# A change to a kernel

A Trainium2 kernel in raw Bass. Each change is traced through the code before it is run; then its result is given, and at the end why.

## The inputs

From the reference program:

~~~python
kernel_name = 'mk_gnn_resnorm_d2_gnn_r8_33d477'
~~~

The reference program's inputs, by name, type and shape:

~~~text
x: float32 [384, 1024]
src: int32 [6528]
dst: int32 [6528]
edge_type_5: int32 [6528]
edge_type_8: int32 [6528]
L0_gnn_edge_type_weights: float32 [4]
L0_gnn_wq: float32 [1024, 1024]
L0_gnn_bq: float32 [1024]
L0_gnn_wk: float32 [1024, 1024]
L0_gnn_bk: float32 [1024]
L0_gnn_wv: float32 [1024, 1024]
L0_gnn_bv: float32 [1024]
L0_gnn_wiq: float32 [1024, 1024]
L0_gnn_biq: float32 [1024]
L0_gnn_wik: float32 [1024, 1024]
L0_gnn_bik: float32 [1024]
L0_gnn_wiv: float32 [1024, 1024]
L0_gnn_biv: float32 [1024]
L0_gnn_wo: float32 [1024, 1024]
L0_gnn_bo: float32 [1024]
L1_gnn_weight: float32 [8, 1024, 1024]
L1_gnn_root: float32 [1024, 1024]
L1_gnn_bias: float32 [1024]
L1_gnn_w_gate: float32 [2048, 1024]
L1_gnn_b_gate: float32 [1024]
~~~

## The kernel

This version passes the check below. Parts that the changes do not touch are left out, as marked.

~~~python
import concourse.bass as bass
from concourse import mybir
from contextlib import ExitStack
F32 = mybir.dt.float32
F32R = mybir.dt.float32r
BF16 = mybir.dt.bfloat16
F16 = mybir.dt.float16
I32 = mybir.dt.int32
ALU = mybir.AluOpType
ACT = mybir.ActivationFunctionType
AX = mybir.AxisListType
P = 128
N = 384
NT = N // P
D = 1024
KT = D // P
H = 16
DH = D // H
E = 6528
EC = E // P
R = 8
EPS = 1e-5
HALF = 512
UNIT = KT * P
# ... lines 25 to 30 stand in the diff
U_GX = U_REL + R * KT
U_GU = U_GX + KT
UNITS = U_GU + KT
XC = 4
KEY_PIECES = KT - RING
OH = 3
# ... lines 37 to 44 left out
def build(nc, x_nat, x_t, edges, keys_src, keys_dst, type_w, bias_f, bo, bias, b_gate, weights, out):
    ctx = ExitStack()
    with ctx:
# ... lines 48 to 50 left out
        def region(size):
            at = place[0]
            place[0] += (size + 31) // 32 * 32
            return at
        def sb(name, cols, dt, at=None, parts=P):
            size = cols * (2 if dt in (BF16, F16) else 4)
            if at is None:
                at = region(size)
            return nc.alloc_sbuf_tensor_at(name, [parts, cols], dt, offset=at)
        raw = sb("raw", RING * UNIT, F32)
        w_hi = sb("w_hi", RING * UNIT, F32R)
        w_lo = sb("w_lo", RING * UNIT, F32R)
        ACTS = KT * N
        z1 = region(2 * 3 * ACTS * 4)
        z1b = z1 + 3 * ACTS * 4
        z2 = region(4 * ACTS * 4)
        onehots = region(2 * OH * N * 2)
        z3 = region(2 * ACTS * 4)
        t1_hi = sb("t1_hi", 3 * ACTS, F32R, z1)
        t1_lo = sb("t1_lo", 3 * ACTS, F32R, z1b)
        erow_at = z1b + (3 * ACTS - 16 * P) * 4
# ... lines 72 to 78 stand in the diff
        pt_hi = sb("pt_hi", 2 * NT * N, F32R, z1 + 2 * NT * N * 4)
        pt_lo = sb("pt_lo", 2 * NT * N, F32R, z1 + 4 * NT * N * 4)
        o_hi = sb("o_hi", ACTS, F32R, z1b + ACTS * 4)
        o_lo = sb("o_lo", ACTS, F32R, z1b + 2 * ACTS * 4)
        a_cnt = sb("a_cnt", R * NT * N, F32, z1)
        a_lo = sb("a_lo", R * NT * N, F32R, z1)
        x1h_hi = sb("x1h_hi", ACTS, F32R, z1b)
        x1h_lo = sb("x1h_lo", ACTS, F32R, z1b + ACTS * 4)
        rcount = sb("rcount", R * N, F32, z1b + 2 * ACTS * 4)
        u_nat = sb("u_nat", ACTS, F32, z1)
        gated = sb("gated", ACTS, F32, z1 + ACTS * 4)
        fixed = sb("fixed", ACTS, F32, z1 + 2 * ACTS * 4)
        digits = sb("digits", NT * N, I32, z1b + NT * N * 4)
# ... lines 92 to 100 left out
        ut_hi = sb("ut_hi", ACTS, F32R, z2)
        ut_lo = sb("ut_lo", ACTS, F32R, z2 + ACTS * 4)
        result = sb("result", ACTS, F32, z2 + 2 * ACTS * 4)
        mean_hi = sb("mean_hi", 2 * N, F32R, z2 + 3 * ACTS * 4)
        mean_lo = sb("mean_lo", 2 * N, F32R, z2 + 3 * ACTS * 4 + 2 * N * 4)
        x1 = sb("x1", ACTS, F32, z2 + 3 * ACTS * 4)
        xt_hi = sb("xt_hi", ACTS, F32R, z3)
        xt_lo = sb("xt_lo", ACTS, F32R, z3 + ACTS * 4)
        v2_hi = sb("v2_hi", ACTS, F32R, z3)
        v2_lo = sb("v2_lo", ACTS, F32R, z3 + ACTS * 4)
# ... lines 111 to 118 left out
        digits_raw = sb("digits_raw", NT * N, I32, mask_at)
# ... lines 120 to 125 left out
        ident = sb("ident", P, F32)
# ... lines 127 to 133 left out
        w_code = sb("w_code", EC, F32)
# ... lines 135 to 140 left out
        bias_col = sb("bias_col", 6 * KT, F32)
# ... lines 142 to 145 left out
        stats = sb("stats", NT * 12, F32)
# ... lines 147 to 151 left out
        bank = [ctx.enter_context(nc.psum_tensor(f"bank{i}", [P, HALF], F32)) for i in range(8)]
        def sem(name):
            return ctx.enter_context(nc.semaphore(name))
        raw_loaded = [sem(f"raw_loaded{j}") for j in range(RING)]
        hi_split = sem("hi_split")
        lo_split = sem("lo_split")
        unit_done = sem("unit_done")
        x_loaded = [sem(f"x_loaded{c}") for c in range(XC)]
        small_loaded = sem("small_loaded")
        keys_loaded = [sem(f"keys_loaded{c}") for c in range(KEY_PIECES)]
        const_made = sem("const_made")
        x_hi = sem("x_hi")
# ... lines 164 to 170 stand in the diff
        oh_ready = sem("oh_ready")
        oh_used = sem("oh_used")
        digits_saved = sem("digits_saved")
        mask_read = sem("mask_read")
# ... lines 175 to 178 left out
        general = sem("general")
        hist_cast = sem("hist_cast")
        hist_decoded = sem("hist_decoded")
# ... lines 182 to 188 stand in the diff
        logit_made = sem("logit_made")
        negmax = sem("negmax")
        exp_done = sem("exp_done")
# ... lines 192 to 197 left out
        o_hi_made = sem("o_hi_made")
        o_ready = sem("o_ready")
# ... lines 200 to 227 left out
        u_turned = sem("u_turned")
        ut_hi_made = sem("ut_hi_made")
        ut_ready = sem("ut_ready")
        tanh_made = sem("tanh_made")
        z_summed = sem("z_summed")
        out_made = sem("out_made")
        stored = sem("stored")
        CODE0 = 4
# ... lines 236 to 242 stand in the diff
        def x1t_tile(x1t, t, half):
            return x1t[:, half * (ACTS // 2):(half + 1) * (ACTS // 2)]\
                .rearrange("p (k n) -> p k n", k=KT // 2)[:, :, t * P:(t + 1) * P]
        block = ctx.enter_context(nc.Block())
        @block.sync
        def _(sp):
            for c in range(XC):
                s = slice(c * ACTS // XC, (c + 1) * ACTS // XC)
                sp.dma_start(xt_raw[:, s], x_t[:, s]).then_inc(x_loaded[c], 16)
                if c == 0:
                    sp.dma_start(raw[:, 0:UNIT], weights[0]).then_inc(raw_loaded[0], 16)
            for j in range(1, RING):
                sp.dma_start(raw[:, j * UNIT:(j + 1) * UNIT], weights[j]).then_inc(raw_loaded[j], 16)
            sp.dma_start(bias_col[:, :], bias_f).then_inc(small_loaded, 16)
            sp.dma_start(erow_i[:, :], edges).then_inc(small_loaded, 16)
            sp.dma_start(tw[:, :], type_w.partition_broadcast(P)).then_inc(small_loaded, 16)
            def load(u, j):
                sp.wait_ge(lo_split, u - RING + 1)
# ... lines 261 to 271 left out
            sp.wait_ge(score_done, H * NT)
            sp.dma_start(x1[:, :], x_nat).then_inc(xres_loaded, 16)
            sp.wait_ge(logit_made, H * NT)
# ... lines 275 to 279 left out
            sp.dma_start(row_bias[:, :], bias.partition_broadcast(P)).then_inc(rb_loaded, 16)
# ... lines 281 to 285 left out
            for t in range(NT):
                sp.wait_ge(out_made, t + 1)
                sp.dma_start(out[t], result[:, t * D:(t + 1) * D]).then_inc(stored, 16)
            sp.wait_ge(stored, 16 * NT)
        @block.gpsimd
        def _(pool):
            g = nc.gpsimd
            g.memset(ident[:, :], 0.0).then_inc(const_made, 1)
# ... lines 294 to 298 left out
            g.affine_select(out=ident[:, :], in_=ident[:, :], compare_op=ALU.not_equal, fill=1.0, base=0,
                            pattern=[[-1, P]], channel_multiplier=1).then_inc(const_made, 1)
            g.affine_select(out=later[:, :], in_=ones[:, :], compare_op=ALU.is_gt, fill=0.0, base=0,
                            pattern=[[1, P]], channel_multiplier=-1).then_inc(const_made, 1)
            def split_lo(u, j):
# ... lines 304 to 310 stand in the diff
                b = h % 3
                pool.wait_ge(rsum, h + 1)
                for t in range(NT):
                    s = slice(t * N, (t + 1) * N)
                    r = sm[:, 12 * b + 9 + t:12 * b + 10 + t]
                    g.tensor_scalar(prob[b][:, s], prob[b][:, s], r, 1.0, ALU.mult, ALU.mult).then_inc(prob_ready, 1)
            with pool.Fori(U_WO // RING + 1, U_ROOT // RING) as i:
# ... lines 318 to 336 left out
        def _(act):
# ... lines 338 to 342 left out
            def split_unit(u):
                if u < UNITS:
                    if u >= RING:
                        act.wait_ge(unit_done, u - RING + 1)
                    split_hi(u, u % RING, u // RING)
            for c in range(XC):
                s = slice(c * ACTS // XC, (c + 1) * ACTS // XC)
                act.wait_ge(x_loaded[c], 16)
                a.activation(xt_hi[:, s], xt_raw[:, s], ACT.Copy).then_inc(x_hi, 1)
# ... lines 352 to 359 left out
            def split_next(first_round, j, lead=0):
                act.wait_ge(raw_loaded[j % RING], (first_round + (j - lead) // RING + 2) * 16)
                s = slice(j % RING * UNIT, (j % RING + 1) * UNIT)
                a.activation(w_hi[:, s], raw[:, s], ACT.Copy).then_inc(hi_split, 1)
            with act.Fori(0, 3) as i:
                for j in range(KT):
                    u = i * KT + j
                    act.wait_ge(unit_done, u + 1)
                    a.activation(t1_hi[:, bass.ds(u * N, N)], bank[j % RING][:, 0:N], ACT.Identity,
                                 bias=bias_col[:, bass.ds(u, 1)]).then_inc(f_hi, 1)
                    split_next(i * 2, j)
            with act.Fori(0, 2) as i:
                for j in range(KT):
                    u = i * KT + j
                    act.wait_ge(unit_done, u + U_F2 + 1)
# ... lines 375 to 392 stand in the diff
                if h >= 3:
                    act.wait_ge(p_turned, NT * (h - 2))
                for t in range(NT):
                    s = slice((h % 2 * NT + t) * N, (h % 2 * NT + t + 1) * N)
                    a.activation(prob[b][:, t * N:(t + 1) * N], logit[:, s], ACT.Exp, scale=SCORE_SCALE,
                                 bias=sm[:, 12 * b + 3 + t:12 * b + 4 + t],
                                 accum_out=sm[:, 12 * b + 6 + t:12 * b + 7 + t]).then_inc(exp_done, 1)
            def take_pt(h):
                b = h % 2
                for m in range(NT):
# ... lines 403 to 405 left out
                    s = slice((b * NT + m) * N, (b * NT + m + 1) * N)
                    a.activation(pt_hi[:, s], bank[4 + m][:, 0:N], ACT.Copy).then_inc(pt_hi_made, 1)
            def take_o(h):
# ... lines 409 to 419 stand in the diff
                    take_pt(i - 3)
                if i >= 4:
                    take_o(i - 4)
            for r in range(R):
                act.wait_ge(digit_cut, r + 1)
                b = r % DIGIT_SLOTS
                a.activation(a_hi[:, r * NT * N:(r + 1) * NT * N], one_digit[:, b * NT * N:(b + 1) * NT * N],
                             ACT.Copy, accum_out=digit_sum[:, r:r + 1]).then_inc(digit_taken, 1)
# ... lines 428 to 430 left out
            a.activation(ones_r[:, :], ones[:, :], ACT.Copy).then_inc(ones_made, 1)
            for u in range(U_ROOT, U_ROOT + RING - 1):
                split_unit(u)
            def take_x1t(t):
                for half in range(2):
                    act.wait_ge(x1_turned, 2 * t + half + 1)
                    a.activation(x1t_tile(x1t_hi, t, half), turned(t, half), ACT.Copy).then_inc(x1t_hi_made, 1)
# ... lines 438 to 440 left out
            with act.If(stands == 0):
                for n in range(2 * 4):
                    act.wait_ge(oh_used, OH + used_after(n))
                    for t in range(NT):
# ... lines 445 to 447 left out
                        a.activation(both_i[:, (m % 2) * N:(m % 2 + 1) * N], bank[(n % 2) * NT + t][:, 0:N],
                                     ACT.Copy).then_inc(hist_cast, 1)
                act.wait_ge(a_made, 1)
                a.activation(a_hi[:, :], a_cnt[:, :], ACT.Copy).then_inc(a_hi_made, 1)
            for r in range(R):
                act.wait_ge(cnt_summed, r + 1)
                a.activation(rcount[:, r * N:(r + 1) * N], bank[2 + r % CNT_BANKS][:, 0:N],
                             ACT.Copy).then_inc(cnt_taken, 1)
            for t in range(1, NT):
                take_x1t(t)
            for u in range(U_ROOT + RING - 1, U_REL + RING - 1):
                split_unit(u)
                if u == U_ROOT + RING:
                    a.activation(x1h_hi[:, :], x1[:, :], ACT.Copy).then_inc(x1h_hi_made, 1)
            def take_mean(n, k):
                act.wait_ge(mean_scaled, n + 1)
                act.wait_ge(unit_done, n + (U_REL - 1))
                b = k % 2
                a.activation(mean_hi[:, b * N:(b + 1) * N], bank[6 + b][:, 0:N],
                             ACT.Copy).then_inc(mean_hi_made, 1)
            with act.Fori(0, R) as r:
                for k in range(KT):
                    n = r * KT + k
                    take_mean(n, k)
                    act.wait_ge(unit_done, n + U_REL)
                    split_next(r * 2 + U_REL // RING, k + RING - 1, RING)
            act.wait_ge(unit_done, U_GX)
            split_unit(U_GX + RING - 1)
            for k in range(KT):
# ... lines 477 to 487 stand in the diff
            d = nc.vector
            chained = [0]
            def after(ins):
                chained[0] += 1
                ins.then_inc(dve, 1)
                v.wait_ge(dve, chained[0])
            d.memset(dup_junk[:, :], 0.0).then_inc(f_lo, RING)
            d.memset(sm[:, :], 0.0).then_inc(oh_used, OH)
            d.memset(rstd[:, :], 0.0).then_inc(mean_ready, 1)
            for c in range(XC):
# ... lines 498 to 503 stand in the diff
            d.tensor_copy(erow_f[:, 0:2 * P], erow_i[:, 0:2 * P]).then_inc(rows_cast, 1)
            d.tensor_copy(erow_f[:, 3 * P:4 * P], erow_i[:, 3 * P:4 * P]).then_inc(rows_cast, 1)
            after(d.tensor_scalar(erow_s[:, P:2 * P], erow_i[:, 2 * P:3 * P], 3, None, ALU.add))
            after(d.tensor_scalar(erow_s[:, 2 * P:3 * P], erow_s[:, P:2 * P], 3, None, ALU.bitwise_and))
            after(d.tensor_tensor(erow_s[:, P:2 * P], erow_s[:, 2 * P:3 * P], erow_s[:, 0:P], ALU.add))
# ... lines 509 to 513 left out
            d.tensor_scalar(tw2[:, :], tw2[:, :], 1.0, None, ALU.add).then_inc(tw_dve, 1)
# ... lines 515 to 526 left out
            def take_tile(u, j):
                v.wait_ge(f_hi, u + 1)
                d.scalar_tensor_tensor(t1_lo[:, bass.ds(u * N, N)], bank[j % RING][:, 0:N],
                                       bias_col[:, bass.ds(u, 1)], t1_hi[:, bass.ds(u * N, N)],
                                       ALU.add, ALU.subtract).then_inc(f_lo, 1)
# ... lines 532 to 543 left out
            def one_hots(c, n, slot, w, w_at):
                v.wait_ge(oh_used, n + 1)
                s = slice(slot * N, (slot + 1) * N)
                d.tensor_scalar(src_oh[:, s], iota16[:, :], cols[:, bass.ds(c + C_SRC, 1)], None,
                                ALU.is_equal).then_inc(oh_ready, 1)
                d.tensor_scalar(dst_oh[:, s], iota16[:, :], cols[:, bass.ds(c + C_DST, 1)],
                                w[:, bass.ds(c + w_at, 1)], ALU.is_equal, ALU.mult).then_inc(oh_ready, 1)
# ... lines 551 to 569 left out
            def take_tile2(u, j):
                v.wait_ge(f_hi, u + (U_F2 + 1))
                d.scalar_tensor_tensor(t2_lo[:, bass.ds(u * N, N)], bank[j % RING][:, 0:N],
                                       bias_col[:, bass.ds(u + U_F2, 1)],
                                       t2_hi[:, bass.ds(u * N, N)],
                                       ALU.add, ALU.subtract).then_inc(f_lo, 1)
            for j in range(KT):
                if j == 2:
                    v.wait_ge(oh_used, OH + EC)
# ... lines 579 to 606 stand in the diff
            after(d.tensor_scalar(m_kind[:, :], m_code[:, :], 3, None, ALU.bitwise_and))
            after(d.tensor_scalar(mask[:, :], m_code[:, :], 0.0, ABSENT, ALU.is_equal, ALU.mult))
            for kind in range(4):
                after(d.tensor_scalar(m_part[:, :], m_kind[:, :], float(kind), tw[:, kind:kind + 1],
                                      ALU.is_equal, ALU.mult))
                ins = d.tensor_tensor(mask[:, :], mask[:, :], m_part[:, :], ALU.add)
                if kind < 3:
                    after(ins)
                else:
                    ins.then_inc(mask_made, 1)
            v.wait_ge(mask_made, 1)
# ... lines 618 to 624 stand in the diff
                if h >= 2:
                    v.wait_ge(exp_done, NT * (h - 1))
                for t in range(NT):
                    m = h * NT + t
                    v.wait_ge(score_done, m + 1)
                    d.tensor_tensor_reduce(logit[:, (h % 2 * NT + t) * N:(h % 2 * NT + t + 1) * N],
                                           bank[m % 4][:, 0:N], mask[:, t * N:(t + 1) * N],
                                           1.0, ABSENT * 10, ALU.add, ALU.max,
                                           sm[:, 12 * b + t:12 * b + t + 1]).then_inc(logit_made, 1)
                v.wait_ge(logit_made, NT * (h + 1))
                d.tensor_scalar(sm[:, 12 * b + 3:12 * b + 6], sm[:, 12 * b:12 * b + 3], -SCORE_SCALE, None,
                                ALU.mult).then_inc(negmax, 1)
            def sums(h):
                b = h % 3
                v.wait_ge(exp_done, NT * (h + 1))
                d.reciprocal(sm[:, 12 * b + 9:12 * b + 12], sm[:, 12 * b + 6:12 * b + 9]).then_inc(rsum, 1)
            def take_pt_lo(h):
                b = h % 2
                for m in range(NT):
                    v.wait_ge(pt_hi_made, NT * h + m + 1)
                    s = slice((b * NT + m) * N, (b * NT + m + 1) * N)
                    d.tensor_tensor(pt_lo[:, s], bank[4 + m][:, 0:N], pt_hi[:, s],
                                    ALU.subtract).then_inc(pt_ready, 1)
            def take_o_lo(h):
# ... lines 649 to 663 stand in the diff
                    sums(i - 1)
                if 3 <= i < H + 3:
# ... lines 666 to 668 left out
            v.wait_ge(pv_done, H)
            for r in range(R):
# ... lines 671 to 673 left out
                d.tensor_scalar(one_digit[:, b * NT * N:(b + 1) * NT * N], digits[:, :], DIGIT_BITS * r,
# ... lines 675 to 678 left out
            for t in range(NT):
                ins = d.tensor_tensor(x1[:, t * D:(t + 1) * D], x1[:, t * D:(t + 1) * D], row_bias[:, :],
# ... lines 681 to 691 stand in the diff
            def apply_norm(t):
                v.wait_ge(rstd_made, t + 1)
                s = slice(t * D, (t + 1) * D)
                d.tensor_scalar(x1[:, s], x1[:, s], mv[:, 2 * t:2 * t + 1], rstd[:, t:t + 1],
                                ALU.subtract, ALU.mult).then_inc(x1_made, 1)
            def take_x1t_lo(t):
                for half in range(2):
                    v.wait_ge(x1t_hi_made, 2 * t + half + 1)
                    d.tensor_tensor(x1t_tile(x1t_lo, t, half), turned(t, half), x1t_tile(x1t_hi, t, half),
                                    ALU.subtract).then_inc(x1t_ready, 1)
            for t in range(NT):
                if t < NT - 1:
                    v.wait_ge(wo_summed, t + 1)
                else:
                    v.wait_ge(unit_done, U_ROOT)
                for half in range(2):
# ... lines 708 to 714 stand in the diff
                    d.tensor_scalar(counted[:, :], digit_total[:, :], float(E), None,
                                    ALU.is_equal).then_inc(counted_made, 1)
# ... lines 717 to 720 left out
            def general_counts():
                waited = [0]
                def then(ins):
                    waited[0] += 1
                    ins.then_inc(general, 1)
# ... lines 726 to 731 left out
                def decode(n):
                    half, p = divmod(n, 4)
                    for t in range(NT):
# ... lines 735 to 741 left out
                        for r, part in ((2 * p, low_i), (2 * p + 1, high_i)):
                            q = a_cnt[:, (r * NT + t) * N:(r * NT + t + 1) * N]
                            if half == 0:
                                ins = d.tensor_copy(q, part[:, :])
                            else:
                                ins = d.tensor_tensor(q, q, part[:, :], ALU.add)
                            then(ins)
                used = 2 * EC
                for n in range(8):
                    half, p = divmod(n, 4)
# ... lines 752 to 774 left out
            with v.Fori(0, R) as r:
                for k in range(KT):
# ... lines 777 to 782 left out
                    d.tensor_tensor(mean_lo[:, b * N:(b + 1) * N], bank[6 + b][:, 0:N],
                                    mean_hi[:, b * N:(b + 1) * N], ALU.subtract).then_inc(mean_ready, 1)
            v.wait_ge(rb_loaded, 16)
            for n in range(2 * NT):
                if n // 2 < NT - 1:
                    v.wait_ge(u_summed, n // 2 + 1)
                else:
                    v.wait_ge(unit_done, U_GX)
                s = slice(n * HALF, (n + 1) * HALF)
                d.tensor_tensor(u_nat[:, s], bank[n][:, :], row_bias[:, (n % 2) * HALF:(n % 2 + 1) * HALF],
                                ALU.add).then_inc(u_made, 1)
            for k in range(KT):
                v.wait_ge(ut_hi_made, k + 1)
                s = slice(k * N, (k + 1) * N)
                d.tensor_tensor(ut_lo[:, s], bank[6 + k % 2][:, 0:N], ut_hi[:, s],
                                ALU.subtract).then_inc(ut_ready, 1)
            v.wait_ge(unit_done, U_GX)
            after(d.tensor_tensor(x1[:, :], x1h_hi[:, :], x1h_lo[:, :], ALU.add))
            v.wait_ge(bg_loaded, 16)
            for t in range(NT):
                s = slice(t * D, (t + 1) * D)
                v.wait_ge(tanh_made, t + 1)
                after(d.tensor_tensor(gated[:, s], gated[:, s], x1[:, s], ALU.subtract))
# ... lines 806 to 818 stand in the diff
        @block.tensor
        def _(pe):
            mm = nc.tensor.matmul
            def three(dst, l_hi, l_lo, r_hi, r_lo, start, stop):
# ... lines 823 to 831 stand in the diff
                    m = bass.ds(at + k * N, N)
                    last = three(bank[j % RING][:, 0:N], w_hi[:, w], w_lo[:, w], src_hi[:, m], src_lo[:, m],
                                 k == 0, k == KT - 1)
                last.then_inc(unit_done, 1)
            pe.wait_ge(f_lo, 1)
            f_unit(0, 0, xt_hi, xt_lo, 0, piecewise=True)
            pe.wait_ge(rows_cast, 4)
            pe.wait_ge(const_made, 7)
            for n in range(4):
                nc.tensor.transpose(bank[7][:, n * EC:(n + 1) * EC], erow_f[:, n * P:(n + 1) * P],
                                    ident[0:EC, 0:EC]).then_inc(cols_turned, 1)
            for j in range(1, KT):
                pe.wait_ge(f_lo, j + 1)
                f_unit(j, j, xt_hi, xt_lo, 0)
            def chunk(n, slot, start, stop, first=4):
                pe.wait_ge(oh_ready, (n + 1) * 2)
                m = slice(slot * N, (slot + 1) * N)
                for t in range(NT):
                    last = mm(bank[first + t][:, 0:N], src_oh[:, slot * N + t * P:slot * N + (t + 1) * P],
                              dst_oh[:, m], start=start, stop=stop)
                last.then_inc(oh_used, 1)
            for j in range(RING):
                pe.wait_ge(f_lo, KT + j + 1)
# ... lines 855 to 857 left out
            with pe.Fori(1, 2 * KT // RING) as i:
                for j in range(RING):
                    pe.wait_ge(f_lo, i * RING + (KT + j + 1))
                    f_unit(i * RING + (KT + j), j, xt_hi, xt_lo, 0)
                    for c in range(OH):
                        chunk(i * (RING * OH) + (j * OH + c), c, False, False)
# ... lines 864 to 910 stand in the diff
                    three(bank[m % 4][:, 0:N], t2_hi[q, sq], t2_lo[q, sq], t2_hi[q, sk], t2_lo[q, sk],
                          True, True).then_inc(score_done, 1)
# ... lines 913 to 918 stand in the diff
                        pe.wait_ge(prob_ready, NT * h + t + 1)
                        s0 = t * N + m * P
                        last = nc.tensor.transpose(bank[4 + m][:, t * P:(t + 1) * P],
                                                   prob[b][:, s0:s0 + P], ident[:, :])
                    last.then_inc(p_turned, 1)
            def weigh_v(h):
                b = h % 2
                if h >= 1:
                    pe.wait_ge(o_ready, h)
                for m in range(NT):
# ... lines 929 to 931 left out
                    last = three(bank[7][:, 0:N], v2_hi[:, sv], v2_lo[:, sv], pt_hi[:, s], pt_lo[:, s],
                                 m == 0, m == NT - 1)
                last.then_inc(pv_done, 1)
            def n_tile(w0, l_hi, l_lo, at, t, start, stop):
                s = slice(at + t * P, at + (t + 1) * P)
                for half in range(2):
                    w = slice(w0 + half * HALF, w0 + (half + 1) * HALF)
# ... lines 939 to 960 stand in the diff
                    k = i - H
                    pe.wait_ge(logit_made, NT * H)
# ... lines 963 to 974 stand in the diff
            for k in range(4):
                n_tile(k * UNIT, o_hi, o_lo, k * N, 2, k == 0, False).then_inc(unit_done, 1)
            for k in range(4, KT - 2):
                pe.wait_ge(o_ready, 2 * k + 2)
                n_unit(U_WO + k, o_hi, o_lo, k, False, False)
            pe.wait_ge(o_ready, H)
            for t in range(NT):
                for k in range(KT - 2, KT):
                    if t == 0:
                        pe.wait_ge(lo_split, U_WO + k + 1)
                    last = n_tile(k % RING * UNIT, o_hi, o_lo, k * N, t, False, k == KT - 1)
                    if t == NT - 1 and k < KT - 1:
                        last.then_inc(unit_done, 1)
                last.then_inc(wo_summed if t < NT - 1 else unit_done, 1)
                if t == 0:
                    pe.wait_ge(digit_taken, R)
                    mm(bank[7][:, 0:R], ones[:, :], digit_sum[:, :], start=True, stop=True).then_inc(total_made, 1)
            def turn_x1(t):
                pe.wait_ge(x1_made, t + 1)
                for half in range(2):
                    for q in range(KT // 2):
                        k = half * (KT // 2) + q
                        last = nc.tensor.transpose(turned(t, half)[:, q, :], x1[:, t * D + k * P:t * D + (k + 1) * P],
                                                   ident[:, :])
                    last.then_inc(x1_turned, 1)
# ... lines 1000 to 1002 left out
            def count(r, with_lo):
# ... lines 1004 to 1006 left out
                for t in range(NT):
                    m = slice((r * NT + t) * N, (r * NT + t + 1) * N)
                    last = mm(dst, ones_r[:, :], a_hi[:, m], start=t == 0, stop=t == NT - 1 and not with_lo)
                if with_lo:
                    for t in range(NT):
                        m = slice((r * NT + t) * N, (r * NT + t + 1) * N)
                        last = mm(dst, ones_r[:, :], a_lo[:, m], start=False, stop=t == NT - 1)
# ... lines 1014 to 1037 left out
            for t in range(NT):
# ... lines 1039 to 1047 left out
                for k in range(2):
                    if t == 0:
                        pe.wait_ge(lo_split, U_ROOT + k + 1)
                    last = n_tile(k * UNIT, x1t_hi, x1t_lo, k * N, t, k == 0, False)
# ... lines 1052 to 1055 left out
            def sum_edges(k, at, with_lo):
                dst = bank[6 + k % 2][:, 0:N]
                for s_ in range(NT):
# ... lines 1059 to 1063 left out
                    last = mm(dst, x1h_lo[:, s], a_hi[:, m], start=False, stop=s_ == NT - 1)
                last.then_inc(agg_done, 1)
            def relations(with_lo):
# ... lines 1067 to 1069 left out
                def weigh_mean(n, k):
                    pe.wait_ge(mean_ready, n + 2)
                    pe.wait_ge(lo_split, n + (U_REL + 1))
                    for t in range(NT):
                        last = n_tile(k % RING * UNIT, mean_hi, mean_lo, k % 2 * N, t, False, False)
                    last.then_inc(unit_done, 1)
# ... lines 1076 to 1088 left out
                for t in range(NT):
                    for k in range(KT - 2, KT):
                        if t == 0:
                            pe.wait_ge(mean_ready, n0 + k + 2)
                            pe.wait_ge(lo_split, n0 + k + U_REL + 1)
                        last = n_tile(k % RING * UNIT, mean_hi, mean_lo, k % 2 * N, t, False, k == KT - 1)
                        if t == NT - 1 and k < KT - 1:
                            last.then_inc(unit_done, 1)
                    last.then_inc(u_summed if t < NT - 1 else unit_done, 1)
            pe.wait_ge(x1h_ready, 1)
            with pe.If(stands == 0):
                relations(True)
            with pe.Else():
                relations(False)
# ... lines 1103 to 1125 stand in the diff
    import concourse.bacc as bacc
    from concourse.bass_utils import run_bass_kernel_spmd as run
    i = {k: np.asarray(v) for k, v in inputs.items()}
    p, n, d = 128, 384, 1024
    kt, nt = d // p, n // p
    e = i["src"].shape[0]
    def f_order(w):
        return w.reshape(kt, p, kt, p).transpose(0, 3, 2, 1).reshape(kt, p, d)
    def n_order(w):
# ... lines 1135 to 1142 stand in the diff
        "x_nat": i["x"].reshape(nt, p, d).transpose(1, 0, 2).reshape(p, nt * d),
        "x_t": i["x"].T.reshape(kt, p, n).transpose(1, 0, 2).reshape(p, kt * n),
        "edges": np.concatenate([i[k].reshape(e // p, p) for k in ("src", "dst", "edge_type_5", "edge_type_8")], 1),
        "keys_src": i["src"], "keys_dst": i["dst"],
        "type_w": g["edge_type_weights"],
        "bias_f": np.concatenate([g[k].reshape(kt, p) for k in ("bq", "bk", "bv", "biq", "bik", "biv")]).T,
# ... lines 1149 to 1159 left out
~~~

## The check

Each version is built for the chip and then run in the instruction-level simulator with its race detector on. The run must end, and the outputs must be finite and agree with the reference within bounds. A version can fail by a data race, a semaphore race, a deadlock, NaN or inf, wrong values, a read of memory that it has not written, or a refusal by the build. The simulator fills memory that was never written with NaN and refuses most reads of bytes that still belong to an earlier tile.

## Change 1, to the kernel above

~~~diff
--- before.py
+++ after.py
@@ -25,6 +25,7 @@
 RING = 4
 U_F1 = 0
 U_F2 = 3 * KT
+U_V2 = 5 * KT
 U_WO = 6 * KT
 U_ROOT = 7 * KT
 U_REL = 8 * KT
@@ -72,7 +73,6 @@
         erow_i = sb("erow_i", 4 * P, I32, erow_at, EC)
         erow_f = sb("erow_f", 4 * P, F32, erow_at + 4 * P * 4, EC)
         erow_s = sb("erow_s", 3 * P, I32, erow_at + 8 * P * 4, EC)
-        v2t = sb("v2t", ACTS, F32, z1 + ACTS * 4)
         logit = sb("logit", 2 * NT * N, F32, z1)
         prob = [sb(f"prob{i}", NT * N, F32, at) for i, at in
                 enumerate((z1 + 6 * NT * N * 4, z1 + 7 * NT * N * 4, z1b))]
@@ -164,7 +164,6 @@
         x_ready = sem("x_ready")
         f_hi = sem("f_hi")
         f_lo = sem("f_lo")
-        v_ev = sem("v_ev")
         rows_cast = sem("rows_cast")
         cols_turned = sem("cols_turned")
         dve = sem("dve")
@@ -182,7 +181,7 @@
         mask_made = sem("mask_made")
         tw_act = sem("tw_act")
         tw_dve = sem("tw_dve")
-        v_turned = sem("v_turned")
+        v_summed = sem("v_summed")
         v_hi = sem("v_hi")
         v_ready = sem("v_ready")
         score_done = sem("score_done")
@@ -236,7 +235,9 @@
         def used_after(n):
             half, p = divmod(n, 4)
             return 2 * EC + 4 * sum(b - a for a, b in HALVES[:half]) + (p + 1) * (HALVES[half][1] - HALVES[half][0])
-        MASK_TILE = 3
+        MASK_GROUPS = (0, 0, 0, 2, 2, 2, 2, 1)
+        MASK_BEFORE_K2 = sum(MASK_GROUPS)
+        assert (MASK_BEFORE_K2 + KT) * OH == EC
         CNT_BANKS = 4
         def turned(t, half):
             return bank[(4 if t == 2 else 6) + half][:, :].rearrange("p (k n) -> p k n", k=KT // 2)
@@ -304,7 +305,9 @@
                 pool.wait_ge(hi_split, u + 1)
                 s = slice(j * UNIT, (j + 1) * UNIT)
                 g.tensor_tensor(w_lo[:, s], raw[:, s], w_hi[:, s], ALU.subtract).then_inc(lo_split, 1)
-            with pool.Fori(0, U_WO // RING + 1) as i:
+            for j in range(1, RING):
+                split_lo(j, j)
+            with pool.Fori(1, U_WO // RING + 1) as i:
                 for j in range(RING):
                     split_lo(i * RING + j, j)
             for h in range(H):
@@ -375,18 +378,16 @@
                     a.activation(t2_hi[:, bass.ds(u * N, N)], bank[j % RING][:, 0:N], ACT.Identity,
                                  bias=bias_col[:, bass.ds(u + U_F2, 1)]).then_inc(f_hi, 1)
                     split_next(i * 2 + U_F2 // RING, j)
-            for j in range(KT):
-                u = U_F2 + 2 * KT + j
-                act.wait_ge(unit_done, u + 1)
-                a.activation(v2t[:, j * N:(j + 1) * N], bank[j % RING][:, 0:N], ACT.Identity,
-                             bias=bias_col[:, u:u + 1]).then_inc(v_ev, 1)
-                split_unit(u + RING)
-            def take_v(n):
-                act.wait_ge(v_turned, n + 1)
-                a.activation(v2_hi[:, n * HALF:(n + 1) * HALF], bank[4 + n % 4][:, :],
-                             ACT.Copy).then_inc(v_hi, 1)
-            for n in range(4):
-                take_v(n)
+            for u in range(U_V2 + RING, U_WO + RING - 2):
+                split_unit(u)
+            for n in range(2 * NT):
+                if n // 2 < NT - 1:
+                    act.wait_ge(v_summed, n // 2 + 1)
+                else:
+                    act.wait_ge(unit_done, U_WO)
+                a.activation(v2_hi[:, n * HALF:(n + 1) * HALF], bank[n][:, :], ACT.Copy).then_inc(v_hi, 1)
+            for u in range(U_WO + RING - 2, U_WO + RING):
+                split_unit(u)
             def softmax(h):
                 b = h % 3
                 act.wait_ge(negmax, h + 1)
@@ -409,11 +410,9 @@
                 act.wait_ge(pv_done, h + 1)
                 q = slice(DH * (h % 2), DH * (h % 2) + DH)
                 s = slice(h // 2 * N, (h // 2 + 1) * N)
-                a.activation(o_hi[q, s], bank[7][q, 0:N], ACT.Copy).then_inc(o_hi_made, 1)
-            softmax(0)
-            for n in range(4, 2 * NT):
-                take_v(n)
-            for i in range(2, H + 4):
+                a.activation(o_hi[q, s], bank[7][q, 0:N], ACT.Identity,
+                             bias=bias_col[q, 5 * KT + h // 2:5 * KT + h // 2 + 1]).then_inc(o_hi_made, 1)
+            for i in range(1, H + 4):
                 if i <= H:
                     softmax(i - 1)
                 if 3 <= i < H + 3:
@@ -477,11 +476,13 @@
                 act.wait_ge(u_turned, k + 1)
                 a.activation(ut_hi[:, k * N:(k + 1) * N], bank[6 + k % 2][:, 0:N],
                              ACT.Copy).then_inc(ut_hi_made, 1)
+                if k % 2:
+                    split_unit(U_GX + RING + k // 2)
             for t in range(NT):
                 s = slice(t * D, (t + 1) * D)
                 a.activation(gated[:, s], u_nat[:, s], ACT.Tanh).then_inc(tanh_made, 1)
-                split_unit(U_GX + RING + t)
-            for u in range(U_GX + RING + NT, UNITS):
+                split_unit(U_GX + 2 * RING + t)
+            for u in range(U_GX + 2 * RING + NT, UNITS):
                 split_unit(u)
         @block.vector
         def _(v):
@@ -498,6 +499,10 @@
                 s = slice(c * ACTS // XC, (c + 1) * ACTS // XC)
                 v.wait_ge(x_hi, c + 1)
                 d.tensor_tensor(xt_lo[:, s], xt_raw[:, s], xt_hi[:, s], ALU.subtract).then_inc(x_ready, 1)
+                if c == 0:
+                    v.wait_ge(hi_split, 1)
+                    d.tensor_tensor(w_lo[:, 0:UNIT], raw[:, 0:UNIT], w_hi[:, 0:UNIT],
+                                    ALU.subtract).then_inc(lo_split, 1)
             v.wait_ge(small_loaded, 48)
             v.wait_ge(const_made, 5)
             d.tensor_copy(iota16[:, :], iota_i[:, :]).then_inc(rows_cast, 1)
@@ -579,28 +584,23 @@
                     for t in range(NT):
                         d.tensor_scalar(digits_raw[:, t * N:(t + 1) * N], bank[4 + t][:, 0:N], DIGIT_LIMIT, None,
                                         ALU.min).then_inc(digits_saved, 1)
-                if j >= MASK_TILE:
-                    for c in range(OH):
-                        n = (j - MASK_TILE) * OH + c
-                        one_hots(n, EC + n, c, w_code, 0)
+                for n in range(sum(MASK_GROUPS[:j]) * OH, sum(MASK_GROUPS[:j + 1]) * OH):
+                    one_hots(n, EC + n, n % OH, w_code, 0)
                 take_tile2(j, j)
             with v.Fori(0, KT // RING) as i:
                 for j in range(RING):
                     for c in range(OH):
-                        n = i * (RING * OH) + ((KT - MASK_TILE + j) * OH + c)
+                        n = i * (RING * OH) + ((MASK_BEFORE_K2 + j) * OH + c)
                         one_hots(n, n + EC, c, w_code, 0)
                     take_tile2(i * RING + (KT + j), j)
-            v.wait_ge(unit_done, U_F2 + KT)
-            v.wait_ge(digits_saved, NT)
-            after(d.tensor_copy(digits[:, :], digits_raw[:, :]))
-            for n in range((2 * KT - MASK_TILE) * OH, EC):
-                one_hots(n, EC + n, n % OH, w_code, 0)
             v.wait_ge(oh_used, OH + 2 * EC)
             for t in range(NT):
                 s = slice(t * N, (t + 1) * N)
                 d.tensor_scalar(m_code[:, s], bank[4 + t][:, 0:N].bitcast(I32), 23, None,
                                 ALU.logical_shift_right).then_inc(mask_read, 1)
             v.wait_ge(mask_read, NT)
+            v.wait_ge(digits_saved, NT)
+            after(d.tensor_copy(digits[:, :], digits_raw[:, :]))
             for t in range(NT):
                 q = m_code[:, t * N + t * P:t * N + (t + 1) * P]
                 after(d.scalar_tensor_tensor(q, ident[:, :], 3.0, q, ALU.mult, ALU.max))
@@ -618,7 +618,7 @@
             def take_v_lo(n):
                 s = slice(n * HALF, (n + 1) * HALF)
                 v.wait_ge(v_hi, n + 1)
-                d.tensor_tensor(v2_lo[:, s], bank[4 + n % 4][:, :], v2_hi[:, s],
+                d.tensor_tensor(v2_lo[:, s], bank[n][:, :], v2_hi[:, s],
                                 ALU.subtract).then_inc(v_ready, 1)
             def logits(h):
                 b = h % 3
@@ -649,15 +649,14 @@
                 v.wait_ge(o_hi_made, h + 1)
                 q = slice(DH * (h % 2), DH * (h % 2) + DH)
                 s = slice(h // 2 * N, (h // 2 + 1) * N)
-                d.tensor_tensor(o_lo[q, s], bank[7][q, 0:N], o_hi[q, s], ALU.subtract).then_inc(o_ready, 1)
-            logits(0)
+                d.scalar_tensor_tensor(o_lo[q, s], bank[7][q, 0:N], bias_col[q, 5 * KT + h // 2:5 * KT + h // 2 + 1],
+                                       o_hi[q, s], ALU.add, ALU.subtract).then_inc(o_ready, 1)
             for n in range(4):
                 take_v_lo(n)
-            logits(1)
-            sums(0)
+            logits(0)
             for n in range(4, 2 * NT):
                 take_v_lo(n)
-            for i in range(2, H + 4):
+            for i in range(1, H + 4):
                 if i < H:
                     logits(i)
                 if i <= H:
@@ -681,11 +680,10 @@
                                       ALU.add)
                 after(ins)
             d.tensor_copy(dup_junk[:, 0:1], sm[:, 0:1]).then_inc(xb_made, 1)
-            def norm_stats(n, t, src):
-                for half in range(2):
-                    ins = d.bn_stats(stats[:, 12 * t + 6 * half:12 * t + 6 * half + 6],
-                                     src[:, t * D + half * HALF:t * D + (half + 1) * HALF])
-                    after(ins)
+            def row_stats(t, half, src):
+                after(d.bn_stats(stats[:, 12 * t + 6 * half:12 * t + 6 * half + 6],
+                                 src[:, t * D + half * HALF:t * D + (half + 1) * HALF]))
+            def norm_stats(t):
                 after(d.bn_aggr(mv[:, 2 * t:2 * t + 2], stats[:, 12 * t:12 * t + 12]))
                 d.tensor_scalar(vare[:, t:t + 1], mv[:, 2 * t + 1:2 * t + 2], EPS, None,
                                 ALU.add).then_inc(var_made, 1)
@@ -708,7 +706,9 @@
                     s = slice(t * D + half * HALF, t * D + (half + 1) * HALF)
                     d.tensor_tensor(x1[:, s], bank[2 * t + half][:, :], x1[:, s], ALU.add).then_inc(res_made, 1)
                 v.wait_ge(res_made, 2 * (t + 1))
-                norm_stats(0, t, x1)
+                for half in range(2):
+                    row_stats(t, half, x1)
+                norm_stats(t)
                 if t == 0:
                     v.wait_ge(total_made, 1)
                     after(d.tensor_reduce(digit_total[:, :], bank[7][:, 0:R], AX.X, ALU.add))
@@ -806,13 +806,14 @@
                 after(d.tensor_tensor(fixed[:, s], gated[:, s], row_bias[:, :], ALU.mult))
                 after(d.scalar_tensor_tensor(fixed[:, s], x1[:, s], 2.0, fixed[:, s], ALU.mult, ALU.add))
             for t in range(NT):
-                v.wait_ge(z_summed, t + 1)
                 for half in range(2):
                     s = slice(t * D + half * HALF, t * D + (half + 1) * HALF)
+                    v.wait_ge(z_summed, 2 * t + half + 1)
                     after(d.tensor_tensor(result[:, s], bank[2 * t + half][:, :], gated[:, s], ALU.mult))
+                    after(d.tensor_tensor(result[:, s], result[:, s], fixed[:, s], ALU.add))
+                    row_stats(t, half, result)
+                norm_stats(t)
                 s = slice(t * D, (t + 1) * D)
-                after(d.tensor_tensor(result[:, s], result[:, s], fixed[:, s], ALU.add))
-                norm_stats(NT, t, result)
                 v.wait_ge(rstd_made, NT + t + 1)
                 d.tensor_scalar(result[:, s], result[:, s], mv[:, 2 * t:2 * t + 1], rstd[:, t:t + 1],
                                 ALU.subtract, ALU.mult).then_inc(out_made, 1)
@@ -823,9 +824,11 @@
                 mm(dst, l_hi, r_hi, start=start, stop=False)
                 mm(dst, l_hi, r_lo, start=False, stop=False)
                 return mm(dst, l_lo, r_hi, start=False, stop=stop)
-            def f_unit(u, j, src_hi, src_lo, at, piecewise=False):
+            def f_unit(u, j, src_hi, src_lo, at, piecewise=False, halfway=None):
                 pe.wait_ge(lo_split, u + 1)
                 for k in range(KT):
+                    if halfway and k == KT // 2:
+                        halfway()
                     if piecewise and k % (KT // XC) == 0:
                         pe.wait_ge(x_ready, k // (KT // XC) + 1)
                     w = slice((j % RING) * UNIT + k * P, (j % RING) * UNIT + (k + 1) * P)
@@ -864,47 +867,33 @@
             pe.wait_ge(f_lo, U_F2 + RING - KT)
             for j in range(KT):
                 pe.wait_ge(f_lo, U_F2 + j + 1)
-                f_unit(U_F2 + j, j, t1_hi, t1_lo, 0)
+                groups = [range(g * OH, (g + 1) * OH) for g in range(sum(MASK_GROUPS[:j]), sum(MASK_GROUPS[:j + 1]))]
+                def mask_chunks():
+                    for n in groups.pop(0):
+                        if n == 0:
+                            pe.wait_ge(digits_saved, NT)
+                        chunk(EC + n, n % OH, n == 0, False)
+                f_unit(U_F2 + j, j, t1_hi, t1_lo, 0, halfway=mask_chunks if len(groups) > 1 else None)
                 if j == 0:
                     for n in range(2 * OH * KT, EC):
                         chunk(n, n % OH, False, n == EC - 1)
-                if j >= MASK_TILE:
-                    for c in range(OH):
-                        n = (j - MASK_TILE) * OH + c
-                        if n == 0:
-                            pe.wait_ge(digits_saved, NT)
-                        chunk(EC + n, c, n == 0, False)
+                if groups:
+                    mask_chunks()
             with pe.Fori(0, KT // RING) as i:
                 for j in range(RING):
                     pe.wait_ge(f_lo, i * RING + (U_F2 + KT + j + 1))
                     f_unit(i * RING + (U_F2 + KT + j), j, t1_hi, t1_lo, ACTS)
                     for c in range(OH):
-                        n = i * (RING * OH) + ((KT - MASK_TILE + j) * OH + c)
+                        n = i * (RING * OH) + ((MASK_BEFORE_K2 + j) * OH + c)
                         chunk(n + EC, c, False, False)
-            pe.wait_ge(f_lo, U_F2 + 2 * KT + RING)
-            mask_left = list(range((2 * KT - MASK_TILE) * OH, EC))
-            for j in range(KT):
-                if j >= RING:
-                    pe.wait_ge(v_ev, j - RING + 1)
-                f_unit(U_F2 + 2 * KT + j, j, t1_hi, t1_lo, 2 * ACTS)
-                for n in mask_left[j * OH:(j + 1) * OH]:
-                    chunk(EC + n, n % OH, False, n == EC - 1)
-            pe.wait_ge(v_ev, KT)
-            def turn_v(n):
-                t, half = divmod(n, 2)
-                if n >= 4:
-                    pe.wait_ge(v_ready, n - 3)
-                for q in range(4):
-                    o = half * 4 + q
-                    last = nc.tensor.transpose(bank[4 + n % 4][:, q * P:(q + 1) * P],
-                                               v2t[:, o * N + t * P:o * N + (t + 1) * P], ident[:, :])
-                last.then_inc(v_turned, 1)
             def scores(h):
                 q = slice(DH * (h % 2), DH * (h % 2) + DH)
                 for t in range(NT):
                     m = h * NT + t
                     if m >= 4:
                         pe.wait_ge(logit_made, m - 3)
+                    else:
+                        pe.wait_ge(v_ready, m + 1)
                     n0 = h // 2 * N
                     sq = slice(n0 + t * P, n0 + (t + 1) * P)
                     sk = slice(ACTS + n0, ACTS + n0 + N)
@@ -913,6 +902,8 @@
             def turn_p(h):
                 b = h % 3
                 for m in range(NT):
+                    if h == 0:
+                        pe.wait_ge(v_ready, 2 * NT)
                     if h >= 1:
                         pe.wait_ge(pt_ready, NT * (h - 1) + m + 1)
                     for t in range(NT):
@@ -939,22 +930,29 @@
                     last = three(bank[2 * t + half][:, :], l_hi[:, s], l_lo[:, s], w_hi[:, w],
                                  w_lo[:, w], start, stop)
                 return last
-            def n_unit(u, l_hi, l_lo, k, start, stop, wait_tile=None):
+            def n_unit(u, l_hi, l_lo, k, start, stop, wait_tile=None, at=0):
                 pe.wait_ge(lo_split, u + 1)
                 for t in range(NT):
                     if wait_tile:
                         wait_tile(t)
-                    last = n_tile(u % RING * UNIT, l_hi, l_lo, k * N, t, start, stop)
+                    last = n_tile(u % RING * UNIT, l_hi, l_lo, at + k * N, t, start, stop)
                 last.then_inc(unit_done, 1)
-            scores(0)
-            pe.wait_ge(mask_read, NT)
-            for n in range(4):
-                turn_v(n)
-            scores(1)
-            for n in range(4, 2 * NT):
-                turn_v(n)
-            scores(2)
-            for i in range(3, H + 4):
+            def v2_tile_free(t):
+                if t < NT - 1:
+                    pe.wait_ge(f_lo, U_V2 + RING - 2 + 2 * t)
+                else:
+                    pe.wait_ge(mask_read, NT)
+            for k in range(KT - 2):
+                n_unit(U_V2 + k, t1_hi, t1_lo, k, k == 0, False, v2_tile_free if k == 0 else None, 2 * ACTS)
+            for t in range(NT):
+                for k in range(KT - 2, KT):
+                    if t == 0:
+                        pe.wait_ge(lo_split, U_V2 + k + 1)
+                    last = n_tile(k % RING * UNIT, t1_hi, t1_lo, 2 * ACTS + k * N, t, False, k == KT - 1)
+                    if t == NT - 1 and k < KT - 1:
+                        last.then_inc(unit_done, 1)
+                last.then_inc(v_summed if t < NT - 1 else unit_done, 1)
+            for i in range(H + 4):
                 if i < H:
                     scores(i)
                 else:
@@ -963,12 +961,10 @@
                     pe.wait_ge(o_ready, 2 * k + 2)
                     pe.wait_ge(lo_split, U_WO + k + 1)
                     n_tile(k * UNIT, o_hi, o_lo, k * N, 0, k == 0, False)
-                if i < H + 3:
+                if 3 <= i < H + 3:
                     turn_p(i - 3)
                 if i >= H:
                     n_tile(k * UNIT, o_hi, o_lo, k * N, 1, k == 0, False)
-                if i == 4:
-                    pe.wait_ge(v_ready, 2 * NT)
                 if i >= 4:
                     weigh_v(i - 4)
             pe.wait_ge(pt_ready, NT * H)
@@ -1103,23 +1099,26 @@
             for k in range(KT):
                 n_unit(U_GX + k, x1t_hi, x1t_lo, k, k == 0, False,
                        (lambda t: pe.wait_ge(u_made, 2 * t + 2)) if k == 0 else None)
-                if k == 0:
-                    for kk in range(KT):
-                        if kk >= 2:
-                            pe.wait_ge(ut_ready, kk - 1)
-                        for t in range(NT):
-                            last = nc.tensor.transpose(
-                                bank[6 + kk % 2][:, t * P:(t + 1) * P],
-                                u_nat[:, t * D + kk * P:t * D + (kk + 1) * P], ident[:, :])
-                        last.then_inc(u_turned, 1)
+                for kk in range(2 * k, min(2 * k + 2, KT)):
+                    if kk >= 2:
+                        pe.wait_ge(ut_ready, kk - 1)
+                    for t in range(NT):
+                        last = nc.tensor.transpose(
+                            bank[6 + kk % 2][:, t * P:(t + 1) * P],
+                            u_nat[:, t * D + kk * P:t * D + (kk + 1) * P], ident[:, :])
+                    last.then_inc(u_turned, 1)
             pe.wait_ge(ut_ready, KT)
             for k in range(KT - RING):
                 n_unit(U_GU + k, ut_hi, ut_lo, k, False, False)
-            for t in range(NT):
+            for n in range(2 * NT):
+                t, half = divmod(n, 2)
                 for k in range(KT - RING, KT):
-                    if t == 0:
+                    if n == 0:
                         pe.wait_ge(lo_split, U_GU + k + 1)
-                    last = n_tile(k % RING * UNIT, ut_hi, ut_lo, k * N, t, False, k == KT - 1)
+                    l = slice(k * N + t * P, k * N + (t + 1) * P)
+                    w = slice(k % RING * UNIT + half * HALF, k % RING * UNIT + (half + 1) * HALF)
+                    last = three(bank[n][:, :], ut_hi[:, l], ut_lo[:, l], w_hi[:, w], w_lo[:, w],
+                                 False, k == KT - 1)
                 last.then_inc(z_summed, 1)
 def kernel(**inputs):
     import numpy as np
@@ -1135,8 +1134,8 @@
         return w.reshape(kt, p, d)
     g = {k[7:]: v for k, v in i.items() if k.startswith("L")}
     weights = np.concatenate(
-        [f_order(g[k]) for k in ("wq", "wk", "wv", "wiq", "wik", "wiv")]
-        + [n_order(g["wo"].T), n_order(g["root"])]
+        [f_order(g[k]) for k in ("wq", "wk", "wv", "wiq", "wik")]
+        + [n_order(g["wiv"].T), n_order(g["wo"].T), n_order(g["root"])]
         + [n_order(w) for w in g["weight"]]
         + [n_order(g["w_gate"][d:]), n_order(g["w_gate"][:d])])
     arrays = {
~~~

### Trace

1. Hunks in order.
 - `U_V2 = 40` is named.
 - `v2t`, `v_ev` and `v_turned` go, and `v_summed` comes.
 - `MASK_GROUPS` replaces `MASK_TILE`.
 - Pool splits units 1 to 3, then a Fori from 1. Unit 0's `w_lo` moves to the vector engine, still on `lo_split`.
 - ACT reads V2 from banks 0 to 5. The V bias moves to `o_hi` and `o_lo`. Softmax loops start at 1.
 - The gate splits in ACT move earlier. The `digits` copy moves after `m_code`.
 - `norm_stats` is divided, and `z_summed` counts halves.
 - PE gets `halfway`, V2 as natural-order units, a uniform attention loop, spread U transposes and half-wise gate sums.
 - `wiv.T` is stored in natural order.

2. V2 shapes. `n_unit(U_V2 + k, t1_hi, t1_lo, k, ..., 2 * ACTS)` has stationary `t1[:, 2*ACTS + k*N + t*P ...]` (tokens) and moving `w[d, o]` from `n_order(g["wiv"].T)`. The output is tokens by features in `bank[2t+half]`, and `v2_hi` at `n*HALF` equals t*D + half*HALF. The old transposes produced the same layout. Values agree apart from the bias.

3. Bias. `biv` sits at column 5*KT. Probabilities are multiplied by the reciprocal sum before `turn_p`, so each row sums to one, and adding the bias to o is equivalent. `bias_col[q, 5*KT + h//2]` covers partitions 64*(h%2) onward, the same range as `o_hi[q]`. The vector instruction has one PSUM tensor and one SBUF tensor, which is legal.

4. Are the V2 banks free? `f_lo` starts at 4 from the `dup_junk` memset. Unit 36 (bank 0) brings it to 41, unit 37 to 42, unit 39 to 44. `v2_tile_free(0)` waits 42 and t=1 waits 44: banks 0 and 1, then 2 and 3, are read. For t=2, banks 4 and 5 held the mask, and `mask_read` 3 covers them.

5. Mask groups. The sum is 9, and (9+8)*3 = 51 = EC.
 - n=5 needs chunk 2, which PE issues halfway through unit 27, needing `f_lo` 28.
 - At j=4, n=11 needs chunk 8, halfway through unit 28, whose `f_lo` 29 is tile 24.
 - At j=7 one group is left, handled after the unit.
 - The Fori gives 27..38 and 39..50. No cycle appears.
 - The last mask chunk no longer carries `stop=True`. The Trainium skill says that flag has no observable effect on hardware, and that hardware allows a synchronised mid-group read.

6. `unit_done` in V2: k=0..5 gives six, k=6 one, the last tile one, reaching 48. ACT splits 44..49 first, the largest wait being 46, which k=5 supplies. PE's `lo_split` 48 needs unit 47, inside that range. Units 50 and 51 wait 47 and 48 after the V2 reads. Pool's `Fori(1, 13)` covers 4..51. Counts close.

7. Attention start. `scores` m=0..3 waits `v_ready` m+1, freeing bank m. DVE does v_lo 0..3, logits(0), then v_lo 4 and 5; ACT's `v_hi` 6 needs only `unit_done` 48. `scores(2)` needs `logit_made` 3 to 5, which logits(0) and logits(1) supply. `turn_p(0)` waits `v_ready` 6 before banks 4 to 6. `logit` at z1 and `prob[0]` at word 6912 overlap `t1_hi`, but their writers follow `score_done`, itself behind V2 in PE order. It closes.

8. `digits` lies in the q part of `t1_lo`. Its copy follows `oh_used` OH+2*EC, and the last chunk comes after unit 39, so both q and k products have finished. Whether `m_code` overlaps `digits_raw` is in omitted lines; nothing is concluded.

9. Gate part. Transposes kk=0,1 follow unit U_GX+0. ACT at k=1 splits U_GX+4, waiting `unit_done` U_GX+1, already given. At k=7 it splits U_GX+7, waiting U_GX+4, given by PE's k=3. `z_summed` rises six times and is waited at 2t+half+1. `row_stats` chains through `after`. Closed.

10. `lo_split` at the start. Before, every increment came from Pool in unit order. Now DVE does unit 0:
 `v.wait_ge(hi_split, 1)` ... `.then_inc(lo_split, 1)`,
 and Pool begins with `split_lo(1, 1)`: `pool.wait_ge(hi_split, 2)`, subtract, `.then_inc(lo_split, 1)`.
 PE's first unit does `pe.wait_ge(lo_split, 1)`. Can Pool's unit 1 meet it? Pool needs only ACT's second `hi_split`. In the printed lines ACT's `x_hi` loop waits on `x_loaded`, and nothing makes ACT or Pool wait for DVE's unit-0 subtraction. The exact ACT splits of units 0 and 1 are in omitted lines.

11. Does another wait cover PE? Inside `f_unit(0, ..., piecewise=True)`, k=0 waits `x_ready` 1. DVE raises that before the unit-0 subtraction, so it proves nothing about `w_lo[:, 0:UNIT]`. `x_ready` 2 comes after it on DVE, but PE reaches that wait only at k=2. At k=0 and k=1 the `l_lo` operand is read with only the ambiguous `lo_split` 1 behind it. If Pool's increment arrives first, PE reads unwritten `w_lo`. `pe.wait_ge(f_lo, 1)` comes from the `dup_junk` memset, earlier still.

12. SP has the same wait: `load(4, 0)` does `sp.wait_ge(lo_split, 1)` and then refills `raw` slot 0. Pool's unit-1 increment can release it while DVE still reads `raw[:, 0:UNIT]`. Later PE waits are safe, since by unit 1 PE has passed `x_ready` 4. The first-value waits therefore have two unordered candidate increments.

13. Could timing hide it? Unit 1 arrives later, after several activation pieces, so DVE probably wins in simulated time. That gives right values but no ordering. A checker of semaphore order sees DVE's and Pool's increments of one semaphore unordered, with waits at 1 that either can meet. Other shared semaphores are ordered by comparison: PE's first `oh_used` needs `oh_ready`, which follows DVE's memset.

14. Weighing: deadlock and values close. The fault met first is the pair of increments on `lo_split`. A data race on `w_lo` or `raw` is its consequence, but the ambiguous wait is present on every schedule. What could still order the pair is an unseen link in ACT's omitted lines. The forecast is a semaphore race.

Verdict before the run: it fails with a semaphore race (chance of passing: 25 in 100).

### Result

The version failed with a semaphore race.

~~~text
SemaphoreRace: Pool (I-324) increments semaphore 105:lo_split from 1 to 2 and is not ordered after SP (I-146)'s wait for it >= 1, which can be met by DVE (I-1399) (incremented it to 1) and also by this update: on hardware the wait may pass after either.
~~~

## Why change 1 failed

Another version passed the same check. Against the failing version:

~~~diff
--- before.py
+++ after.py
@@ -235,9 +235,9 @@
         def used_after(n):
             half, p = divmod(n, 4)
             return 2 * EC + 4 * sum(b - a for a, b in HALVES[:half]) + (p + 1) * (HALVES[half][1] - HALVES[half][0])
-        MASK_GROUPS = (0, 0, 0, 2, 2, 2, 2, 1)
+        MASK_GROUPS = (0, 0, 0, 2, 2, 2, 2, 0)
         MASK_BEFORE_K2 = sum(MASK_GROUPS)
-        assert (MASK_BEFORE_K2 + KT) * OH == EC
+        assert (MASK_BEFORE_K2 + KT + 1) * OH == EC
         CNT_BANKS = 4
         def turned(t, half):
             return bank[(4 if t == 2 else 6) + half][:, :].rearrange("p (k n) -> p k n", k=KT // 2)
@@ -305,6 +305,7 @@
                 pool.wait_ge(hi_split, u + 1)
                 s = slice(j * UNIT, (j + 1) * UNIT)
                 g.tensor_tensor(w_lo[:, s], raw[:, s], w_hi[:, s], ALU.subtract).then_inc(lo_split, 1)
+            pool.wait_ge(lo_split, 1)
             for j in range(1, RING):
                 split_lo(j, j)
             with pool.Fori(1, U_WO // RING + 1) as i:
@@ -593,6 +594,8 @@
                         n = i * (RING * OH) + ((MASK_BEFORE_K2 + j) * OH + c)
                         one_hots(n, n + EC, c, w_code, 0)
                     take_tile2(i * RING + (KT + j), j)
+            for n in range(EC - OH, EC):
+                one_hots(n, EC + n, n % OH, w_code, 0)
             v.wait_ge(oh_used, OH + 2 * EC)
             for t in range(NT):
                 s = slice(t * N, (t + 1) * N)
@@ -937,13 +940,22 @@
                         wait_tile(t)
                     last = n_tile(u % RING * UNIT, l_hi, l_lo, at + k * N, t, start, stop)
                 last.then_inc(unit_done, 1)
-            def v2_tile_free(t):
+            for t in range(NT):
                 if t < NT - 1:
                     pe.wait_ge(f_lo, U_V2 + RING - 2 + 2 * t)
                 else:
                     pe.wait_ge(mask_read, NT)
-            for k in range(KT - 2):
-                n_unit(U_V2 + k, t1_hi, t1_lo, k, k == 0, False, v2_tile_free if k == 0 else None, 2 * ACTS)
+                for k in range(2):
+                    if t == 0:
+                        pe.wait_ge(lo_split, U_V2 + k + 1)
+                    last = n_tile(k * UNIT, t1_hi, t1_lo, 2 * ACTS + k * N, t, k == 0, False)
+                    if t == NT - 1:
+                        last.then_inc(unit_done, 1)
+                if t == 0:
+                    for n in range(EC - OH, EC):
+                        chunk(EC + n, n % OH, False, n == EC - 1)
+            for k in range(2, KT - 2):
+                n_unit(U_V2 + k, t1_hi, t1_lo, k, False, False, at=2 * ACTS)
             for t in range(NT):
                 for k in range(KT - 2, KT):
                     if t == 0:
~~~

`lo_split` gets its first increments from two engines. The vector engine subtracts unit 0 and increments after `v.wait_ge(hi_split, 1)`. Pool starts at `split_lo(1, 1)`, needs only `hi_split` 2, and increments too. Neither waits for the other, so either can bring the count to 1. In the run DVE (I-1399) did, and Pool (I-324) took it from 1 to 2. The message names SP (I-146)'s wait for 1. That is likely `load` for unit 4, where `sp.wait_ge(lo_split, u - RING + 1)` gives 1; its call is left out. The rule behind the message: an increment that could also meet a wait must be ordered after it, or after the increments that the wait counts; Pool's is ordered after neither.

The repair's `pool.wait_ge(lo_split, 1)` stands before Pool's first increment. Only the vector engine can then supply the first count, so a count of 1 means that unit 0 is split. That cures the ambiguity. Before the change Pool made every `lo_split` increment, in unit order.

A chip could be harmed (not run). The Trainium skill's architecture overview says that engines run in parallel and synchronise only through semaphores. If Pool finished first, SP could refill `raw` slot 0 while the subtraction reads it, and the tensor engine could read the part of `w_lo[:, 0:UNIT]` for k=0 and k=1 unwritten, as `x_ready` 1 is raised before that subtraction.

The trace in hindsight. The decisive step was 10, which found DVE's and Pool's unordered first increments. Step 12 found the reported SP wait and worked out its value of 1. Step 11 rightly showed that `x_ready` 1 does not protect the tensor engine. The message settles the doubt left in steps 10 and 14, whether an omitted ACT line ordered the two: none did. It also bears out step 13's guess that DVE arrives first in the simulator. Step 12 took unit 4's load from a call that is left out, and step 8 left the `digits_raw` overlap open; the result does not settle that overlap. The data race on `w_lo` and `raw`, named as a consequence, is removed in the passing version by the same Pool wait.

To carry over. When one unit's work moves to another engine but keeps incrementing the old counting semaphore, check that the old engine's next increment is ordered after the moved one. Otherwise a wait for the first count no longer says which unit is finished.
